# A change to a kernel

A Trainium2 kernel in raw Bass. Each change is traced through the code before it is run; then its result is given, and at the end why.

## The kernel

This version passes the check below. Parts that the changes do not touch are left out, as marked.

~~~python
from contextlib import ExitStack
import numpy as np
import concourse.bass as bass
from concourse import mybir
F32 = mybir.dt.float32
BF16 = mybir.dt.bfloat16
ALU = mybir.AluOpType
ACT = mybir.ActivationFunctionType
AX = mybir.AxisListType
P = 128
B, L = 64, 750
T = 5
D = 256
KC = D // P
NT = 4
BT = B // NT
R = BT * T
N = B * T
C1, K1, S1 = 32, 15, 8
C2, K2, S2 = 64, 7, 4
K3, S3 = 9, 5
TM = P // C1
# ... lines 23 to 46 stand in the diff
        out[name] = (at, n)
        at += n
    return out, at
COL, NCOL = places(COLS)
ROW, NROW = places(ROWS)
CON, NCON = places(CONST)
def tower(nc, a, out):
    with ExitStack() as ctx:
        def sb(name, shape, dt=F32):
            return ctx.enter_context(nc.sbuf_tensor(name, shape, dt))
        sems = {}
        def S(name):
            if name not in sems:
                sems[name] = ctx.enter_context(nc.semaphore(name))
            return sems[name]
        ps = ctx.enter_context(nc.psum_tensor("ps", [P, 8, 512], F32))
        xw = sb("xw", [P, NG, B])
        w1 = sb("w1", [P, NJ, P])
        w2 = sb("w2", [P, 2, P])
# ... lines 66 to 79 stand in the diff
        eb2 = sb("eb2", [E, D])
        cols = sb("cols", [P, NCOL])
        rows = sb("rows", [R, NROW])
        con = sb("con", [P, NCON])
# ... lines 84 to 90 stand in the diff
        def row(name):
            at, n = ROW[name]
            return rows[:, at:at + n]
        def cst(name, p=slice(None)):
            at, n = CON[name]
            return con[p, at:at + n]
        ident = cst("ident")
        ARENA = max(78 * B, 2 * FG * N)
        arena = sb("arena", [P, ARENA])
        H1 = arena[:, 0:25 * B].rearrange("p (u b) -> p u b", b=B)
# ... lines 101 to 109 stand in the diff
        Y = sb("Y", [R, NT, D])
        Z = sb("Z", [R, NT, D])
# ... lines 112 to 122 stand in the diff
        bc = sb("bc", [P, N])
        diag = sb("diag", [R, NT, R])
        st = sb("st", [R, NT, 6])
        mv = sb("mv", [R, NT, 2])
        ve = sb("ve", [R, NT])
        sd = sb("sd", [R, NT])
        rs = sb("rs", [R, NT])
        rt = sb("rt", [R, NT])
# ... lines 131 to 139 stand in the diff
        wsum = sb("wsum", [P, 2])
        wsc = sb("wsc", [P, 2])
        wiv = sb("wiv", [P, 2])
        cwq = sb("cwq", [P, 24])
        lg = sb("lg", [R, NT, E])
        lm = sb("lm", [R, NT])
        oh = sb("oh", [R, NT, E])
        ohT = sb("ohT", [E, N])
        dmask = fq[0:R, 0:E * N].rearrange("p (e i n) -> p e i n", e=E, i=NT)
        mask = arena[:, 0:E * N].rearrange("p (e n) -> p e n", e=E)
# ... lines 150 to 156 stand in the diff
        def _(sp):
            def load(dst, name, sem):
                sp.dma_start(dst, a[name]).then_inc(S(sem), 16)
            load(xw[:], "xw", "ld_x")
            load(w1[:], "w1", "ld_x")
            load(cols[:], "cols", "ld_cols")
            load(con[:], "con", "ld_con")
            load(w2[:], "w2", "ld_w2")
            load(w3[:], "w3", "ld_w3")
            load(w4[:], "w4", "ld_w4")
# ... lines 167 to 177 stand in the diff
                if e >= RING:
                    sp.wait_ge(S("mid_used"), (e - RING + 1) * FG)
                sp.dma_start(ring1[:, e % RING], a["e1"][e]).then_inc(S(f"ld_e{e % RING}"), 16)
                sp.dma_start(ring2[:, e % RING], a["e2"][e]).then_inc(S(f"ld_e{e % RING}"), 16)
            o = out.rearrange("(i b) t d -> (b t) i d", i=NT)
            for i in range(NT):
                sp.wait_ge(S("out_ready"), i + 1)
                sp.dma_start(o[:, i, :], Y[:, i, :]).then_inc(S("stored"), 16)
            sp.wait_ge(S("stored"), 16 * NT)
        @block.gpsimd
        def _(pool):
            n = [0]
            def step(ins):
                n[0] += 1
                ins.then_inc(S("pool_steps"), 1)
            def settle():
                pool.wait_ge(S("pool_steps"), n[0])
            for dst, done in ((H1[:, 0, :], None), (H1[64:128, 24, :], "h1_zeros"), (H2[0:64, 0:4, :], None),
                              (H2[0:64, 28, :], None), (H2[64:128, 0:3, :], None),
                              (H2[64:128, 27:29, :], None), (H3[:, :, 0, :], None), (H3[:, :, 6, :], "h3_zeros")):
                step(nc.gpsimd.memset(dst, 0.0))
# ... lines 199 to 207 stand in the diff
                pool.wait_ge(S("w_scale"), w + 1)
                step(nc.gpsimd.tensor_scalar(src[:], src[:], wsc[:, w:w + 1], ROUND, ALU.mult, ALU.add))
                settle()
                step(nc.gpsimd.tensor_scalar(src[:], src[:], ROUND, 1.0, ALU.subtract, ALU.min))
# ... lines 212 to 214 left out
        def _(act):
            def copy_out(dst, src):
                return nc.scalar.activation(dst, src, ACT.Identity)
            act.wait_ge(S("angles"), 1)
            nc.scalar.activation(cs[:], ang[:], ACT.Sin).then_inc(S("sincos"), 1)
            act.wait_ge(S("ld_cols"), 16)
            act.wait_ge(S("h1_zeros"), 1)
            for j in range(NJ):
                act.wait_ge(S("conv1"), j + 1)
                src = ps[:, j, :].rearrange("p (g b) -> p g b", b=B)
                if j < NJ - 1:
                    nc.scalar.activation(H1[:, 1 + j:23 + j:3, :], src, ACT.Gelu,
                                         bias=col("b1")).then_inc(S("h1"), 1)
                else:
                    nc.scalar.activation(H1[:, 3:22:3, :], src[:, 0:7, :], ACT.Gelu, bias=col("b1"))
                    nc.scalar.activation(H1[0:64, 24, :], src[0:64, 7, :], ACT.Gelu,
                                         bias=col("b1", 0, slice(0, 64))).then_inc(S("h1"), 1)
            act.wait_ge(S("h3_zeros"), 1)
            for q in range(3):
                act.wait_ge(S("conv2"), q + 1)
                src = ps[:, 3 + q, :].rearrange("p (u b) -> p u b", b=B)
                nc.scalar.activation(H2[0:64, 4 + 8 * q:12 + 8 * q, :], src[0:64], ACT.Gelu,
                                     bias=col("b2", 0, slice(0, 64)))
                nc.scalar.activation(H2[64:128, 3 + 8 * q:11 + 8 * q, :], src[64:128], ACT.Gelu,
                                     bias=col("b2", 0, slice(64, 128))).then_inc(S("h2"), 1)
            for m in range(KC):
                act.wait_ge(S("conv3"), m + 1)
                nc.scalar.activation(H3[:, m, 1:6, :], ps[:, 6 + m, 0:N].rearrange("p (t b) -> p t b", b=B),
                                     ACT.Gelu, bias=col("b3", m)).then_inc(S("h3"), 1)
            for m in range(KC):
                act.wait_ge(S("conv4"), m + 1)
                nc.scalar.activation(H4[:, m, :].rearrange("p (b t) -> p t b", t=T),
                                     ps[:, m, 0:N].rearrange("p (t b) -> p t b", b=B),
                                     ACT.Gelu, bias=col("b4", m)).then_inc(S("h4"), 1)
# ... lines 249 to 252 left out
            act.wait_ge(S("ld_f1"), 16)
            nc.scalar.activation(f1q[:], f1[:], ACT.Abs, accum_out=wsum[:, 0:1])
            act.wait_ge(S("ld_f2"), 16)
# ... lines 256 to 262 stand in the diff
                nc.scalar.activation(sd[:], ve[:], ACT.Sqrt).then_inc(S(tag + "_root"), 1)
            def half_T(tag, affine=None):
                act.wait_ge(S(tag + "_turned"), 1)
                if affine:
                    nc.scalar.activation(ZT[:, 0, :], ps[:, 0, 0:N], ACT.Identity, bias=col(affine[1], 0),
                                         scale=col(affine[0], 0)).then_inc(S(tag + "_T"), 1)
                else:
                    copy_out(ZT[:, 0, :], ps[:, 0, 0:N]).then_inc(S(tag + "_T"), 1)
# ... lines 271 to 282 stand in the diff
            for g in range(FG):
                act.wait_ge(S("hid_scaled"), g + 1)
                nc.scalar.activation(hidc[:, g, :], hid[:, g, :], ACT.Identity, bias=col("cb", g),
                                     scale=cwq[:, 3 * g + 1:3 * g + 2]).then_inc(S("tap1"), 1)
# ... lines 287 to 323 stand in the diff
            copy_out(ohT[:], ps[0:E, 3, 0:N]).then_inc(S("oh_T"), 1)
            for e in range(0, E, 2):
                act.wait_ge(S("mask_bc"), e + 1)
                copy_out(mask[:, e, :], ps[:, 4 + e % 4, 0:N]).then_inc(S("mask_a"), 1)
            for u in range(E * FG):
# ... lines 329 to 331 left out
                nc.scalar.activation(mid[:, u % MID, :], ps[:, u % 4, 0:N], ACT.Relu,
                                     bias=col("eb1", u)).then_inc(S("mid_relu"), 1)
            act.wait_ge(S("moe"), 1)
            copy_out(yT[:, 0, :], ps[:, 6, 0:N]).then_inc(S("moe_T"), 1)
        @block.vector
        def _(dve):
            n = [0]
            def step(ins):
                n[0] += 1
                ins.then_inc(S("dve_steps"), 1)
            def settle():
                dve.wait_ge(S("dve_steps"), n[0])
# ... lines 344 to 351 stand in the diff
            settle()
            step(V_.tensor_scalar(trn[:, 0, :], ang[:, 0, :], 1.0 / (2 * PI), 0.25, ALU.mult, ALU.add))
            step(V_.tensor_scalar(trn[:, 1, :], ang[:, 1, :], 1.0 / (2 * PI), None, ALU.mult))
            settle()
            step(V_.tensor_scalar(trn[:], trn[:], ROUND, None, ALU.add))
            settle()
            step(V_.tensor_scalar(trn[:], trn[:], ROUND, None, ALU.subtract))
            settle()
            for c in TURN:
                step(V_.scalar_tensor_tensor(out=ang[:], in0=trn[:], scalar=-c, in1=ang[:],
                                             op0=ALU.mult, op1=ALU.add))
                settle()
# ... lines 364 to 373 stand in the diff
                V_.tensor_tensor(Y[:, 2 * h:2 * h + 2, :], ps[0:R, 2 + h, :].rearrange("p (i d) -> p i d", i=2),
                                 b5, ALU.add).then_inc(S("conv5_biased"), 1)
            dve.wait_ge(S("sincos"), 1)
            dve.wait_ge(S("h5"), 2)
            yv = Y[:].rearrange("p i (h k c) -> p (i h) k c", h=HB, c=2)
# ... lines 379 to 386 stand in the diff
            step(V_.tensor_tensor(zv[:, :, :, 1], yv[:, :, :, 0], sinb, ALU.mult))
            settle()
            step(V_.tensor_tensor(zv[:, :, :, 0], zv[:, :, :, 0], t0, ALU.subtract))
            V_.tensor_tensor(zv[:, :, :, 1], zv[:, :, :, 1], t1, ALU.add).then_inc(S("roped"), 1)
            def inverse_root(tag):
                dve.wait_ge(S(tag + "_root"), 1)
                step(V_.reciprocal(rs[:], sd[:]))
                settle()
                step(V_.tensor_tensor(rt[:], rs[:], rs[:], ALU.mult))
                settle()
                step(V_.tensor_tensor(rt[:], rt[:], ve[:], ALU.mult))
                settle()
                step(V_.tensor_scalar(rt[:], rt[:], -0.5, 1.5, ALU.mult, ALU.add))
# ... lines 400 to 407 left out
            V_.tensor_scalar(cwq[:], cols[:, COL["cw"][0]:COL["cw"][0] + 24], wiv[:, 0:1], None,
                             ALU.mult).then_inc(S("w_scale"), 2)
            dve.wait_ge(S("squares"), 1)
            V_.tensor_scalar(ve[:], ve[:], 1.0 / D, 1e-8, ALU.mult, ALU.add).then_inc(S("rms_var"), 1)
# ... lines 412 to 416 left out
            def layernorm(tag, bias=None, dst=Z):
# ... lines 418 to 423 left out
                V_.tensor_scalar(ve[:], mv[:, :, 1], 1e-5, None, ALU.add).then_inc(S(tag + "_var"), 1)
                dve.wait_ge(S(tag + "_var"), 1)
                inverse_root(tag)
                for i in range(NT):
                    V_.tensor_scalar(dst[:, i, :], X[:, i, :], mv[:, i, 0:1], rs[:, i:i + 1],
                                     ALU.subtract, ALU.mult).then_inc(S(tag + "_z"), 1)
                if bias:
                    dve.wait_ge(S(tag + "_z"), NT)
                    step(V_.tensor_tensor(X[:], X[:], row(bias).unsqueeze(1).to_broadcast([R, NT, D]), ALU.add))
                    settle()
            def half_T(tag, affine=None):
                dve.wait_ge(S(tag + "_turned"), 2)
                if affine:
                    V_.tensor_scalar(ZT[:, 1, :], ps[:, 1, 0:N], col(affine[0], 1), col(affine[1], 1),
# ... lines 438 to 470 stand in the diff
                step(V_.reciprocal(qs[:], amax[:]))
                step(V_.tensor_scalar(iv[:], amax[:], 1.0 / 127.0, None, ALU.mult))
                settle()
                step(V_.tensor_scalar(qs[:], qs[:], 127.0, None, ALU.mult))
                settle()
            def diagonal(sc, tag):
                V_.tensor_tensor(diag[:], ident[0:R, 0:R].unsqueeze(1).to_broadcast([R, NT, R]),
                                 sc[:].unsqueeze(2).to_broadcast([R, NT, R]), ALU.mult).then_inc(S(tag), 1)
            layernorm("ln1")
            dve.wait_ge(S("ln1_z"), NT)
            step(V_.tensor_reduce(amax[:], Z[:], AX.X, ALU.max, apply_absolute_value=True))
# ... lines 482 to 488 left out
            V_.tensor_scalar(Zq[:], Z[:], -128.0, None, ALU.max).then_inc(S("zq"), 1)
# ... lines 490 to 495 left out
            for g in range(FG):
                dve.wait_ge(S("ff1"), g + 1)
                V_.tensor_tensor(hid[:, g, :], ps[:, FFB[g], 0:N], bc[:], ALU.mult).then_inc(S("hid_scaled"), 1)
            dve.wait_ge(S("hid_scaled"), FG)
            for g in range(FG):
# ... lines 501 to 507 left out
                V_.scalar_tensor_tensor(out=dst[:, :, 0:T - 1], in0=src[:, :, 1:T],
                                        scalar=cwq[:, 3 * g + 2:3 * g + 3], in1=dst[:, :, 0:T - 1],
                                        op0=ALU.mult, op1=ALU.add).then_inc(S("conv_done"), 1)
# ... lines 511 to 522 left out
            for g in range(FG):
                step(V_.tensor_tensor(hid[:, g, :], hid[:, g, :], bc[:], ALU.mult))
            settle()
            step(V_.tensor_scalar(hid[:], hid[:], ROUND, None, ALU.add))
            settle()
            step(V_.tensor_scalar(hid[:], hid[:], ROUND, 127.0, ALU.subtract, ALU.min))
            settle()
            V_.tensor_scalar(hq[:], hid[:], -128.0, None, ALU.max).then_inc(S("hq"), 1)
            for i in range(NT):
                dve.wait_ge(S("ff2"), i // 2 + 1)
                step(V_.scalar_tensor_tensor(out=X[:, i, :], in0=ps[0:R, 2 + i // 2, (i % 2) * D:(i % 2 + 1) * D],
# ... lines 534 to 596 stand in the diff
            dve.wait_ge(S("logits"), 1)
            step(V_.tensor_tensor(lg[:], ps[0:R, 2, 0:NT * E].rearrange("p (i e) -> p i e", i=NT),
                                  row("gb").unsqueeze(1).to_broadcast([R, NT, E]), ALU.add))
            settle()
            step(V_.tensor_reduce(lm[:], lg[:], AX.X, ALU.max))
            settle()
            step(V_.tensor_tensor(lg[:], lg[:], lm[:].unsqueeze(2).to_broadcast([R, NT, E]), ALU.is_equal))
            settle()
            step(V_.tensor_tensor(lg[:], lg[:], cst("rank", slice(0, R)).unsqueeze(1).to_broadcast([R, NT, E]),
                                  ALU.mult))
            settle()
            step(V_.tensor_reduce(lm[:], lg[:], AX.X, ALU.max))
            settle()
            V_.tensor_tensor(oh[:], lg[:], lm[:].unsqueeze(2).to_broadcast([R, NT, E]),
                             ALU.is_equal).then_inc(S("onehot"), 1)
            dve.wait_ge(S("onehot"), 1)
            for e in range(E):
                V_.tensor_tensor(dmask[:, e], identb[0:R, 0:R].unsqueeze(1).to_broadcast([R, NT, R]),
                                 oh[:, :, e].unsqueeze(2).to_broadcast([R, NT, R]),
                                 ALU.mult).then_inc(S("mask_diag"), 1)
# ... lines 617 to 619 left out
            dve.wait_ge(S("mask_a"), E // 2)
            dve.wait_ge(S("mask_v"), E // 2)
            for u in range(E * FG):
                dve.wait_ge(S("mid_relu"), u + 1)
                V_.tensor_tensor(mid[:, u % MID, :], mid[:, u % MID, :], mask[:, u // FG, :],
                                 ALU.mult).then_inc(S("mid"), 1)
            dve.wait_ge(S("moe"), 2)
            V_.tensor_copy(yT[:, 1, :], ps[:, 7, 0:N]).then_inc(S("moe_T"), 1)
            for h in range(2):
                dve.wait_ge(S("moe_turned"), h + 1)
                V_.tensor_tensor(Y[:, 2 * h:2 * h + 2, :], ps[0:R, h, :].rearrange("p (i d) -> p i d", i=2),
                                 Y[:, 2 * h:2 * h + 2, :], ALU.add).then_inc(S("out_ready"), 2)
        @block.tensor
        def _(pe):
            mm = nc.tensor.matmul
            pe.wait_ge(S("ld_x"), 32)
            for j in range(NJ):
                mm(ps[:, j, :], w1[:, j, :], xw[:], start=True, stop=True).then_inc(S("conv1"), 1)
            pe.wait_ge(S("ld_w2"), 16)
            pe.wait_ge(S("h1"), NJ)
# ... lines 640 to 646 left out
            pe.wait_ge(S("h2"), 3)
# ... lines 648 to 660 left out
            def token_major(bank, lhs, rhs, sem, nk=KC):
                for i in range(NT):
                    for k in range(nk):
                        ins = mm(ps[0:R, bank + i // 2, (i % 2) * D:(i % 2 + 1) * D],
                                 lhs(k, i), rhs(k), start=(k == 0), stop=(k == nk - 1))
                    if i % 2:
                        ins.then_inc(S(sem), 1)
            def tile(x):
                return lambda k, i: x[:, k, i * R:(i + 1) * R]
            token_major(2, tile(H4), lambda k: w5[:, k, :], "conv5")
            pe.wait_ge(S("ones"), 1)
            pe.wait_ge(S("w_sums"), 1)
            mm(ps[:, 4, 0:2], ones[:], wsum[:], start=True, stop=True).then_inc(S("w_total"), 1)
            def turn(src, tag, wait):
                pe.wait_ge(S("ld_con"), 16)
                for k in range(KC):
                    for i in range(NT):
                        if k == 0:
                            pe.wait_ge(S(wait), i + 1)
# ... lines 680 to 723 stand in the diff
                    ins = nc.tensor.transpose(ps[:, k, :].bitcast(BF16)[:, i * R:(i + 1) * R],
                                              Zq[:, i, k * P:(k + 1) * P], identb[0:R, 0:R])
                ins.then_inc(S("zq_turned"), 1)
            pe.wait_ge(S("iv1_diag"), 1)
            mm(ps[:, 2, 0:N], ones[0:R, :], diag[:], start=True, stop=True).then_inc(S("iv1_bc"), 1)
            pe.wait_ge(S("zq_T"), 2)
            pe.wait_ge(S("w_ternary"), 2)
            for g in range(FG):
                if g >= 5:
                    pe.wait_ge(S("hid_scaled"), g - 4)
                for k in range(KC):
                    ins = mm(ps[:, FFB[g], 0:N], f1q[:, k * FF + g * P:k * FF + (g + 1) * P], ZqT[:, k, :],
# ... lines 736 to 738 left out
            for i in range(NT):
                ins = nc.tensor.transpose(ps[0:R, 0, i * P:(i + 1) * P], mx1[:, i * R:(i + 1) * R], ident)
            ins.then_inc(S("mx1_turned"), 1)
            pe.wait_ge(S("qs2_diag"), 1)
# ... lines 743 to 803 stand in the diff
            for i in range(NT):
                for k in range(KC):
                    ins = mm(ps[0:R, 2, i * E:(i + 1) * E], ZT[:, k, i * R:(i + 1) * R], gw[:, k, :],
# ... lines 807 to 809 left out
            for i in range(NT):
                ins = nc.tensor.transpose(ps[0:E, 3, i * R:(i + 1) * R], oh[:, i, :], ident[0:R, 0:R])
            ins.then_inc(S("oh_turned"), 1)
            for e in range(E):
# ... lines 814 to 816 left out
                mm(ps[:, 4 + e % 4, 0:N], onesb[0:R, :], dmask[:, e], start=True, stop=True).then_inc(S("mask_bc"), 1)
            pe.wait_ge(S("oh_T"), 1)
            pe.wait_ge(S("mask_a"), E // 2)
            pe.wait_ge(S("mask_v"), E // 2)
# ... lines 821 to 823 left out
            for u in range(E * FG + LAG):
                if u < E * FG:
                    e, g = u // FG, u % FG
                    if g == 0:
                        pe.wait_ge(S(f"ld_e{e % RING}"), 32 * (e // RING + 1))
# ... lines 829 to 852 left out
def _turned(w):
    o, i = w.shape
    return np.ascontiguousarray(w.T.reshape(i // P, P, o).transpose(1, 0, 2))
def _halves(v):
    return v.reshape(-1, P).T
def _layout(x):
# ... lines 859 to 870 left out
    for t in range(TM):
        for s in range(2):
            k = t + 4 * s - 1
            if k >= 0:
                w[t, :, s, :, :] = f["L0_tok_w2"][:, :, k].T[:, None, :]
    a["w2"] = w.reshape(P, 2, P)
    w = np.zeros((2, C2, 5, D), np.float32)
    for k in range(K3):
        w[k % 2, :, k // 2, :] = f["L0_tok_w3"][:, :, k].T
    a["w3"] = w.reshape(P, 5, D)
    w = np.zeros((P, KC, 3, P), np.float32)
    for g in range(D // 8):
        m, c = g // 16, (g % 16) * 8
# ... lines 884 to 898 stand in the diff
    a["eb2"] = f["L1_ffn_b2"]
# ... lines 900 to 926 stand in the diff
    return {k: np.ascontiguousarray(v) for k, v in a.items()}
def kernel(**inputs):
# ... lines 929 to 936 left out
    out = nc.dram_tensor("out", (B, T, D), F32, kind="ExternalOutput").ap()
# ... lines 938 to 940 left out
~~~

## The check

Each version is built for the chip and then run in the instruction-level simulator with its race detector on. The run must end, and the outputs must be finite and agree with the reference within bounds. A version can fail by a data race, a semaphore race, a deadlock, NaN or inf, wrong values, a read of memory that it has not written, or a refusal by the build. The simulator fills memory that was never written with NaN and refuses most reads of bytes that still belong to an earlier tile. The race detector takes semaphore waits and drains, with what follows from them, as order. Queue order serves between TensorE's matmuls and transposes, except in the row-tile case below; on another engine it does not order a compute instruction's write after an earlier compute instruction's read, whatever the distance. It also counts as data races, when nothing orders them, two engines on one PSUM bank and 32-partition quadrant, reads included; two matmuls from different row tiles of one tiling mode into one bank and quadrant; and two Pool instructions in which different Q7 cores both read or both write the same 16 partitions, the cores being counted from each operand's start partition. A wait on an engine's compute instruction covers its earlier compute instructions. Most reads of SBUF or PSUM bytes last written under another tensor's name are refused, padding included.

## Change 1, to the kernel above

~~~diff
--- before.py
+++ after.py
@@ -23,24 +23,24 @@
 NG, NJ = 8, 3
 WIN = NJ * TM * S1
 L1, L2 = 94, 24
-HA, DA = 8, 32
-HB, DB = 16, 16
+HA = 8
+HB = 16
+DB = D // HB
 FF = 1024
 FG = FF // P
 E = 8
-RING = 3
+RING = 4
 ROUND = 12582912.0
-BIG = 1e30
 PI = float(np.pi)
 TURN = [6.28125]
 TURN.append(float((np.float32(2 * np.pi - TURN[0]).view(np.uint32) & np.uint32(0xFFFFF000)).view(np.float32)))
 TURN.append(float(np.float32(2 * np.pi - TURN[0] - TURN[1])))
-COLS = [("b1", 1), ("b2", 1), ("b3", 2), ("b4", 2), ("bq0", 2), ("bk0", 2), ("cw", 24), ("cb", 8),
-        ("bq1", 2), ("bk1", 2), ("g1", 2), ("h1", 2), ("bq2", 2), ("bk2", 2), ("g2", 2), ("h2", 2),
+COLS = [("b1", 1), ("b2", 1), ("b3", 2), ("b4", 2), ("cw", 24), ("cb", 8),
+        ("g1", 2), ("h1", 2), ("g2", 2), ("h2", 2),
         ("eb1", 64)]
-ROWS = [("b5", D), ("nw", D), ("bv0", D), ("bo0", D), ("bv1", D), ("bo1", D), ("bv2", D), ("bo2", D),
+ROWS = [("b5", D), ("nw", D), ("bo0", D), ("bo1", D), ("bo2", D),
         ("gb", E), ("fr", 8)]
-CONST = [("ident", P), ("same", R), ("ohq", R), ("ohk", NT * R), ("par", 2), ("tpos", 1), ("rank", E)]
+CONST = [("ident", P), ("tpos", 1), ("rank", E)]
 def places(table):
     at, out = 0, {}
     for name, n in table:
@@ -66,14 +66,13 @@
         w3 = sb("w3", [P, 5, D])
         w4 = sb("w4", [P, KC, 3, P])
         w5 = sb("w5", [P, KC, D])
-        wqkv0 = sb("wqkv0", [P, KC, 3 * D])
-        wo0 = sb("wo0", [P, KC, D])
+        wqkv = [sb(f"wqkv{l}", [P, KC, 2, 3 * P]) for l in range(3)]
+        wo = [sb(f"wo{l}", [P, KC, D]) for l in range(3)]
+        bqkv = sb("bqkv", [P, 3, 3 * P])
         f1 = sb("f1", [P, KC * FF])
         f2 = sb("f2", [P, FG * D])
         fq = sb("fq", [P, 2 * KC * FF], BF16)
         f1q, f2q = fq[:, 0:KC * FF], fq[:, KC * FF:]
-        wA = sb("wA", [P, KC, 4 * D])
-        wB = sb("wB", [P, KC, 4 * D])
         gw = sb("gw", [P, KC, E])
         ring1 = sb("ring1", [P, RING, KC, FF])
         ring2 = sb("ring2", [P, RING, FG, D])
@@ -84,7 +83,6 @@
         identb = sb("identb", [P, P], BF16)
         ones = sb("ones", [P, P])
         onesb = sb("onesb", [P, P], BF16)
-        ohb = sb("ohb", [P, R + NT * R], BF16)
         def col(name, i=0, p=slice(None)):
             at = COL[name][0] + i
             return cols[p, at:at + 1]
@@ -101,9 +99,9 @@
         H2 = arena[:, 25 * B:54 * B].rearrange("p (u b) -> p u b", b=B)
         H3 = arena[:, 54 * B:68 * B].rearrange("p (m u b) -> p m u b", m=KC, b=B)
         H4 = arena[:, 68 * B:78 * B].rearrange("p (m n) -> p m n", m=KC)
-        SC = NT * NT * R
-        prob = [arena[0:R, i * SC:(i + 1) * SC] for i in range(2)]
-        probT = [arena[0:R, (2 + i) * SC:(3 + i) * SC] for i in range(2)]
+        prod = arena[:, 0:T * T * P].rearrange("p (i j f) -> p i j f", i=T, j=T)
+        ropet = arena[0:R, 1024:2048].rearrange("p (c h k) -> p c h k", c=2, k=8)
+        junk = arena[0:R, 0:D]
         hid = arena[:, 0:FG * N].rearrange("p (g n) -> p g n", g=FG)
         hidc = arena[:, FG * N:2 * FG * N].rearrange("p (g n) -> p g n", g=FG)
         X = sb("X", [R, NT, D])
@@ -112,11 +110,9 @@
         Zq = sb("Zq", [R, NT, D], BF16)
         ZT = sb("ZT", [P, KC, N])
         ZqT = sb("ZqT", [P, KC, N], BF16)
-        QT = sb("QT", [P, KC, N])
-        KT = sb("KT", [P, KC, 2, N])
-        V = sb("V", [R, NT, HB, DB + 1])
-        V0 = sb("V0", [R, NT, D])
-        O = sb("O", [R, NT, D])
+        QKV = sb("QKV", [P, T, 3, P])
+        SC = sb("SC", [P, T, T, 8])
+        smax = sb("smax", [P, T, 8])
         OT = sb("OT", [P, KC, N])
         hq = sb("hq", [P, FG, N], BF16)
         mx1 = sb("mx1", [P, N])
@@ -131,9 +127,6 @@
         amax = sb("amax", [R, NT])
         qs = sb("qs", [R, NT])
         iv = sb("iv", [R, NT])
-        smax = sb("smax", [R, HB])
-        rsum = sb("rsum", [R, 2, HB])
-        parb = sb("parb", [P, 2, KC, 2])
         ang = sb("ang", [R, 2, 8])
         trn = sb("trn", [R, 2, 8])
         cs = sb("cs", [R, 2, 8])
@@ -150,7 +143,6 @@
         MID = 4
         mid = arena[:, E * N:(E + MID) * N].rearrange("p (e n) -> p e n", e=MID)
         yT = arena[:, (E + MID) * N:(E + MID + KC) * N].rearrange("p (e n) -> p e n", e=KC)
-        bvv = [sb(f"bvv{li}", [R, 2 * HB, DB]) for li in range(2)]
         FFB = [3, 4, 5, 6, 7, 3, 4, 5]
         block = ctx.enter_context(nc.Block())
         @block.sync
@@ -167,11 +159,14 @@
             load(w5[:], "w5", "ld_w5")
             sp.dma_start(rows[:], a["rows"].partition_broadcast(R)).then_inc(S("ld_rows"), 16)
             load(f1[:], "f1", "ld_f1")
-            load(wqkv0[:], "wqkv0", "ld_qkv0")
-            load(wo0[:], "wo0", "ld_wo0")
+            for h in range(2):
+                sp.dma_start(bqkv[64 * h:64 * h + 64], a["bqkv"][h].partition_broadcast(64)).then_inc(S("ld_bqkv"), 16)
+            load(wqkv[0][:], "wqkv0", "ld_w0")
+            load(wo[0][:], "wo0", "ld_w0")
             load(f2[:], "f2", "ld_f2")
-            load(wA[:], "wA", "ld_wA")
-            load(wB[:], "wB", "ld_wB")
+            for l in (1, 2):
+                load(wqkv[l][:], f"wqkv{l}", f"ld_w{l}")
+                load(wo[l][:], f"wo{l}", f"ld_w{l}")
             load(gw[:], "gw", "ld_gw")
             load(eb2[:], "eb2", "ld_gw")
             for e in range(E):
@@ -199,9 +194,8 @@
                 settle()
                 if done:
                     pool.sem_inc(S(done), 1)
-            nc.gpsimd.memset(ones[:], 1.0)
-            nc.gpsimd.memset(onesb[:], 1.0)
-            step(nc.gpsimd.memset(V[:, :, :, DB:DB + 1], 1.0))
+            step(nc.gpsimd.memset(ones[:], 1.0))
+            step(nc.gpsimd.memset(onesb[:], 1.0))
             settle()
             pool.sem_inc(S("ones"), 1)
             for w, (src, dst) in enumerate(((f1, f1q), (f2, f2q))):
@@ -256,7 +250,7 @@
             nc.scalar.activation(f2q[:], f2[:], ACT.Abs, accum_out=wsum[:, 1:2]).then_inc(S("w_sums"), 1)
             act.wait_ge(S("roped"), 1)
             for i in range(NT):
-                ins = nc.scalar.activation(V0[:, i, :], Z[:, i, :], ACT.Square, accum_out=ve[:, i:i + 1])
+                ins = nc.scalar.activation(junk, Z[:, i, :], ACT.Square, accum_out=ve[:, i:i + 1])
             ins.then_inc(S("squares"), 1)
             def root(tag):
                 act.wait_ge(S(tag + "_var"), 1)
@@ -271,12 +265,11 @@
             root("rms")
             root("ln0")
             half_T("ln0")
-            for m in range(KC):
-                act.wait_ge(S("q0"), m + 1)
-                nc.scalar.activation(QT[:, m, :], ps[:, 2 + m, 0:N], ACT.Identity,
-                                     bias=col("bq0", m)).then_inc(S("q0_T"), 1)
-            act.wait_ge(S("out0"), 1)
-            copy_out(OT[:, 0, :], ps[:, 0, 0:N]).then_inc(S("out0_T"), 1)
+            def attended(l):
+                act.wait_ge(S("mixed"), 2 * l + 1)
+                copy_out(OT[:].rearrange("p h (b t) -> p t h b", t=T)[:, 0:4],
+                         ps[:, 5, :].rearrange("p (t h b) -> p t h b", t=4, h=2)).then_inc(S("mixed_T"), 1)
+            attended(0)
             root("ln1")
             act.wait_ge(S("zq_turned"), 1)
             copy_out(ZqT[:, 0, :], ps[:, 0, :].bitcast(BF16)[:, 0:N]).then_inc(S("zq_T"), 1)
@@ -287,37 +280,17 @@
             for g in range(FG):
                 act.wait_ge(S("conv_done"), g + 1)
                 nc.scalar.activation(hid[:, g, :], hidc[:, g, :], ACT.Silu).then_inc(S("silu"), 1)
-            def softmax_attention(tag):
-                for m in range(KC):
-                    act.wait_ge(S(tag + "_q"), m + 1)
-                    nc.scalar.activation(QT[:, m, :], ps[:, 2 + m, 0:N], ACT.Identity,
-                                         bias=col("bq" + tag[-1], m)).then_inc(S(tag + "_q_T"), 1)
-                def exps(i):
-                    act.wait_ge(S(tag + "_less"), i + 1)
-                    nc.scalar.activation(prob[i % 2], prob[i % 2], ACT.Exp,
-                                         scale=DB ** -0.5).then_inc(S(tag + "_exp"), 1)
-                def turned(i):
-                    act.wait_ge(S(tag + "_ptr"), i + 1)
-                    if i >= 2:
-                        act.wait_ge(S(tag + "_av"), i - 1)
-                    copy_out(probT[i % 2].rearrange("p (k n) -> p k n", k=4)[:, 0:3, :],
-                             ps[0:R, 4 * (i % 2):4 * (i % 2) + 3, 0:4 * R]).then_inc(S(tag + "_pT"), 1)
-                    copy_out(probT[i % 2].rearrange("p (k n) -> p k n", k=4)[:, 3, :],
-                             ps[0:R, 4 * (i % 2) + 3, 0:4 * R]).then_inc(S(tag + "_pT"), 1)
-                exps(0)
-                for i in range(NT):
-                    if i + 1 < NT:
-                        exps(i + 1)
-                    turned(i)
-                act.wait_ge(S(tag + "_oturned"), 1)
-                copy_out(OT[:, 0, :], ps[:, 0, 0:N]).then_inc(S(tag + "_o_T"), 1)
+            def softmax_attention(l):
+                act.wait_ge(S("less"), l)
+                nc.scalar.activation(SC[:], SC[:], ACT.Exp, scale=DB ** -0.5).then_inc(S("exp"), 1)
+                attended(l)
             root("ln2")
             half_T("ln2")
-            softmax_attention("att1")
+            softmax_attention(1)
             root("pre")
             root("ln3")
             half_T("ln3", ("g1", "h1"))
-            softmax_attention("att2")
+            softmax_attention(2)
             root("ln4")
             half_T("ln4", ("g2", "h2"))
             act.wait_ge(S("oh_turned"), 1)
@@ -344,8 +317,6 @@
             V_ = nc.vector
             dve.wait_ge(S("ld_con"), 16)
             V_.tensor_copy(identb[:], ident).then_inc(S("const_bf"), 1)
-            V_.tensor_copy(ohb[:, 0:R], cst("ohq")).then_inc(S("const_bf"), 1)
-            V_.tensor_copy(ohb[:, R:], cst("ohk")).then_inc(S("const_bf"), 1)
             dve.wait_ge(S("ld_rows"), 16)
             for s in range(2):
                 step(V_.tensor_scalar(ang[:, s, :], row("fr"), cst("tpos", slice(0, R)), None, ALU.mult))
@@ -364,10 +335,6 @@
             step(V_.tensor_scalar(ang[:, 0, :], ang[:, 0, :], PI / 2, None, ALU.add))
             settle()
             V_.tensor_scalar(ang[:], ang[:], 3.1415925, -3.1415925, ALU.min, ALU.max).then_inc(S("angles"), 1)
-            dve.wait_ge(S("ld_cols"), 16)
-            for li, nm in enumerate(("bk1", "bk2")):
-                for m in range(KC):
-                    step(V_.tensor_scalar(parb[:, li, m, :], cst("par"), col(nm, m), None, ALU.mult))
             b5 = row("b5").unsqueeze(1).to_broadcast([R, 2, D])
             for h in range(2):
                 dve.wait_ge(S("conv5"), h + 1)
@@ -379,8 +346,7 @@
             zv = Z[:].rearrange("p i (h k c) -> p (i h) k c", h=HB, c=2)
             cosb = cs[:, 0, :].unsqueeze(1).to_broadcast([R, NT * HB, 8])
             sinb = cs[:, 1, :].unsqueeze(1).to_broadcast([R, NT * HB, 8])
-            t0 = O[:].rearrange("p i d -> p (i d)")[:, 0:512].rearrange("p (h k) -> p h k", k=8)
-            t1 = O[:].rearrange("p i d -> p (i d)")[:, 512:1024].rearrange("p (h k) -> p h k", k=8)
+            t0, t1 = ropet[:, 0], ropet[:, 1]
             step(V_.tensor_tensor(t0, yv[:, :, :, 1], sinb, ALU.mult))
             step(V_.tensor_tensor(t1, yv[:, :, :, 1], cosb, ALU.mult))
             step(V_.tensor_tensor(zv[:, :, :, 0], yv[:, :, :, 0], cosb, ALU.mult))
@@ -438,33 +404,56 @@
                                      ALU.mult, ALU.add).then_inc(S(tag + "_T"), 1)
                 else:
                     V_.tensor_copy(ZT[:, 1, :], ps[:, 1, 0:N]).then_inc(S(tag + "_T"), 1)
-            def add_out(sem, banks, nxt):
+            def add_out(sem, before, banks):
                 for h in range(2):
-                    dve.wait_ge(S(sem), h + 1)
+                    dve.wait_ge(S(sem), before + h + 1)
                     step(V_.tensor_tensor(X[:, 2 * h:2 * h + 2, :],
                                           ps[0:R, banks + h, :].rearrange("p (i d) -> p i d", i=2),
                                           X[:, 2 * h:2 * h + 2, :], ALU.add))
                 settle()
             layernorm("ln0", "bo0")
             half_T("ln0")
-            for m in range(KC):
-                dve.wait_ge(S("k0"), m + 1)
-                V_.tensor_scalar(KT[:, m, 0, :], ps[:, 4 + m, 0:N], col("bk0", m), None,
-                                 ALU.add).then_inc(S("k0_T"), 1)
-            for h in range(2):
-                dve.wait_ge(S("v0"), h + 1)
-                V_.tensor_tensor(V0[:, 2 * h:2 * h + 2, :], ps[0:R, 6 + h, :].rearrange("p (i d) -> p i d", i=2),
-                                 row("bv0").unsqueeze(1).to_broadcast([R, 2, D]),
-                                 ALU.add).then_inc(S("v0_sb"), 1)
-            for c in range(2):
-                dve.wait_ge(S("s0"), c + 1)
-                V_.tensor_tensor(prob[c].rearrange("p (k u q) -> p k u q", k=4, u=4),
-                                 ps[0:R, 4 * c:4 * c + 4, 0:4 * R].rearrange("p k (u q) -> p k u q", u=4),
-                                 cst("same", slice(0, R)).unsqueeze(1).unsqueeze(1).to_broadcast([R, 4, 4, R]),
-                                 ALU.mult).then_inc(S("s0_sb"), 1)
-            dve.wait_ge(S("out0"), 2)
-            V_.tensor_copy(OT[:, 1, :], ps[:, 1, 0:N]).then_inc(S("out0_T"), 1)
-            add_out("o0", 2, None)
+            def attention(l, heads, bank_out):
+                hh = heads // 2
+                dh = D // heads
+                for t in range(T):
+                    dve.wait_ge(S("qkv"), T * l + t + 1)
+                    step(V_.tensor_tensor(QKV[:, t].rearrange("p c f -> p (c f)"), ps[:, t, 0:3 * P], bqkv[:, l, :],
+                                          ALU.add))
+                settle()
+                for i in range(T):
+                    step(V_.tensor_tensor(prod[:, i], QKV[:, i, 0:1, :].to_broadcast([P, T, P]),
+                                          QKV[:, :, 1, :], ALU.mult))
+                settle()
+                sc = SC[:, :, :, 0:hh]
+                scf = SC[:].rearrange("p i j h -> p (i j h)")[:, 0:T * T * hh]
+                scv = scf.rearrange("p (i j h) -> p i j h", i=T, j=T)
+                step(V_.tensor_reduce(scf, prod.rearrange("p i j f -> p (i j f)")
+                                      .rearrange("p (x d) -> p x d", d=dh), AX.X, ALU.add))
+                settle()
+                if l:
+                    step(V_.tensor_reduce(smax[:], scv.rearrange("p i j h -> p i h j"), AX.X, ALU.max))
+                    settle()
+                    V_.tensor_tensor(scv, scv, smax[:].unsqueeze(2).to_broadcast([P, T, T, hh]),
+                                     ALU.subtract).then_inc(S("less"), 1)
+                    dve.wait_ge(S("exp"), l)
+                    step(V_.tensor_reduce(smax[:], scv.rearrange("p i j h -> p i h j"), AX.X, ALU.add))
+                    settle()
+                    step(V_.reciprocal(smax[:], smax[:]))
+                    settle()
+                    step(V_.tensor_tensor(scv, scv, smax[:].unsqueeze(2).to_broadcast([P, T, T, hh]), ALU.mult))
+                    settle()
+                for i in range(T):
+                    V_.tensor_tensor(prod[:, i].rearrange("p j (h d) -> p j h d", h=hh),
+                                     QKV[:, :, 2, :].rearrange("p j (h d) -> p j h d", h=hh),
+                                     scv[:, i].unsqueeze(3).to_broadcast([P, T, hh, dh]),
+                                     ALU.mult).then_inc(S("weighted"), 1)
+                dve.wait_ge(S("mixed"), 2 * l + 2)
+                V_.tensor_copy(OT[:].rearrange("p h (b t) -> p h b t", t=T)[:, :, :, 4],
+                               ps[:, 6, 0:P].rearrange("p (h b) -> p h b", h=2)).then_inc(S("mixed_T"), 1)
+                add_out("projected", 2 * l, bank_out)
+            dve.wait_ge(S("ld_bqkv"), 32)
+            attention(0, HA, 0)
             def act_scale(tag):
                 step(V_.tensor_scalar(amax[:], amax[:], 1e-5, None, ALU.max))
                 settle()
@@ -534,63 +523,16 @@
                                              scalar=iv[:, i:i + 1], in1=X[:, i, :],
                                              op0=ALU.mult, op1=ALU.add))
             settle()
-            def softmax_attention(tag, li):
-                nm = "bk1" if li == 0 else "bk2"
-                for m in range(KC):
-                    dve.wait_ge(S(tag + "_k"), m + 1)
-                    for par in range(2):
-                        ins = V_.tensor_scalar(KT[:, m, par, :], ps[:, 4 + m, 0:N], con[:, CON["par"][0] + par:CON["par"][0] + par + 1],
-                                               parb[:, li, m, par:par + 1], ALU.mult, ALU.add)
-                    ins.then_inc(S(tag + "_k_T"), 1)
-                for h in range(2):
-                    dve.wait_ge(S(tag + "_v"), h + 1)
-                    V_.tensor_tensor(V[:, 2 * h:2 * h + 2, :, 0:DB].rearrange("p i h d -> p (i h) d"),
-                                     ps[0:R, 6 + h, :].rearrange("p (x d) -> p x d", d=DB),
-                                     bvv[li][:], ALU.add).then_inc(S(tag + "_v_sb"), 1)
-                def less_max(i):
-                    dve.wait_ge(S(tag + "_s"), i + 1)
-                    s = ps[0:R, 4 * (i % 2):4 * (i % 2) + 4, 0:4 * R].rearrange("p k (u n) -> p k u n", u=4)
-                    if i >= 1:
-                        dve.wait_ge(S(tag + "_less"), i)
-                    step(V_.tensor_reduce(smax[:].rearrange("p (k u) -> p k u", k=4), s, AX.X, ALU.max))
-                    settle()
-                    if i >= 2:
-                        dve.wait_ge(S(tag + "_ptr"), i - 1)
-                    V_.tensor_tensor(prob[i % 2].rearrange("p (k u n) -> p k u n", k=4, u=4), s,
-                                     smax[:].rearrange("p (k u) -> p k u", k=4).unsqueeze(3).to_broadcast([R, 4, 4, R]),
-                                     ALU.subtract).then_inc(S(tag + "_less"), 1)
-                def normalise(i):
-                    dve.wait_ge(S(tag + "_av"), i + 1)
-                    av = ps[0:R, 4 * (i % 2), 0:HB * (DB + 1)].rearrange("p (h d) -> p h d", h=HB)
-                    step(V_.reciprocal(rsum[:, i % 2, :], av[:, :, DB]))
-                    settle()
-                    V_.tensor_tensor(O[:, i, :].rearrange("p (h d) -> p h d", h=HB), av[:, :, 0:DB],
-                                     rsum[:, i % 2, :].unsqueeze(2).to_broadcast([R, HB, DB]),
-                                     ALU.mult).then_inc(S(tag + "_o"), 1)
-                less_max(0)
-                less_max(1)
-                for i in range(NT):
-                    normalise(i)
-                    if i + 2 < NT:
-                        less_max(i + 2)
-                dve.wait_ge(S(tag + "_oturned"), 2)
-                V_.tensor_copy(OT[:, 1, :], ps[:, 1, 0:N]).then_inc(S(tag + "_o_T"), 1)
-                add_out(tag + "_wo", 2, None)
-            for li in range(2):
-                for h in range(2):
-                    step(V_.tensor_copy(bvv[li][:].rearrange("p (i h) d -> p i (h d)", i=2)[:, h, :],
-                                        row("bv%d" % (li + 1))))
-            settle()
             layernorm("ln2", "bo1")
             half_T("ln2")
-            softmax_attention("att1", 0)
+            attention(1, HB, 0)
             step(V_.tensor_copy(Y[:], X[:]))
             settle()
             layernorm("pre", dst=X)
             dve.wait_ge(S("pre_z"), NT)
             layernorm("ln3", "bo2")
             half_T("ln3", ("g1", "h1"))
-            softmax_attention("att2", 1)
+            attention(2, HB, 0)
             step(V_.tensor_tensor(Y[:], Y[:], X[:], ALU.add))
             layernorm("ln4")
             half_T("ln4", ("g2", "h2"))
@@ -680,44 +622,27 @@
                         ins = nc.tensor.transpose(ps[:, k, i * R:(i + 1) * R], src[:, i, k * P:(k + 1) * P],
                                                   ident[0:R, 0:R])
                     ins.then_inc(S(tag), 1)
-            def project(w, at, bank, sem):
-                for m in range(KC):
+            turn(Z, "ln0_turned", "ln0_z")
+            def attention(l, ln):
+                pe.wait_ge(S(f"ld_w{l}"), 32)
+                pe.wait_ge(S(ln + "_T"), 2)
+                for t in range(T):
                     for k in range(KC):
-                        ins = mm(ps[:, bank + m, 0:N], w[:, k, at + m * P:at + (m + 1) * P], ZT[:, k, :],
-                                 start=(k == 0), stop=(k == 1))
-                    ins.then_inc(S(sem), 1)
-            turn(Z, "ln0_turned", "ln0_z")
-            pe.wait_ge(S("ld_qkv0"), 16)
-            pe.wait_ge(S("ln0_T"), 2)
-            project(wqkv0, 0, 2, "q0")
-            project(wqkv0, D, 4, "k0")
-            token_major(6, tile(ZT), lambda k: wqkv0[:, k, 2 * D:3 * D], "v0")
-            pe.wait_ge(S("q0_T"), 2)
-            pe.wait_ge(S("k0_T"), 2)
-            for c in range(2):
-                if c == 1:
-                    pe.wait_ge(S("v0_sb"), 2)
-                for ti in range(2):
-                    i = 2 * c + ti
-                    for m in range(KC):
-                        for h in range(4):
-                            ins = mm(ps[0:R, 4 * c + h, (2 * ti + m) * R:(2 * ti + m + 1) * R],
-                                     KT[32 * h:32 * h + 32, m, 0, i * R:(i + 1) * R],
-                                     QT[32 * h:32 * h + 32, m, i * R:(i + 1) * R], start=True, stop=True)
-                ins.then_inc(S("s0"), 1)
-            pe.wait_ge(S("s0_sb"), 2)
-            for m in range(KC):
-                for i in range(NT):
-                    for h in range(4):
-                        ins = mm(ps[32 * h:32 * h + 32, m, i * R:(i + 1) * R],
-                                 V0[:, i, (4 * m + h) * DA:(4 * m + h + 1) * DA],
-                                 prob[i // 2][:, (4 * h + 2 * (i % 2) + m) * R:(4 * h + 2 * (i % 2) + m + 1) * R],
-                                 start=True, stop=True)
-                ins.then_inc(S("out0"), 1)
-            pe.wait_ge(S("ld_wo0"), 16)
-            pe.wait_ge(S("out0_T"), 2)
-            token_major(2, tile(OT), lambda k: wo0[:, k, :], "o0")
-            pe.wait_ge(S("const_bf"), 3)
+                        for h in range(2):
+                            ins = mm(ps[64 * h:64 * h + 64, t, 0:3 * P], ZT[:, k, t:N:T], wqkv[l][:, k, h, :],
+                                     start=(k == 0), stop=(k == 1))
+                    ins.then_inc(S("qkv"), 1)
+                for i in range(T):
+                    pe.wait_ge(S("weighted"), T * l + i + 1)
+                    for j in range(T):
+                        ins = mm(ps[:, 5 + i // 4, (i % 4) * P:(i % 4 + 1) * P], prod[:, i, j, :], ident,
+                                 start=(j == 0), stop=(j == T - 1))
+                    if i >= 3:
+                        ins.then_inc(S("mixed"), 1)
+                pe.wait_ge(S("mixed_T"), 2 * l + 2)
+                token_major(0, tile(OT), lambda k: wo[l][:, k, :], "projected")
+            attention(0, "ln0")
+            pe.wait_ge(S("const_bf"), 1)
             pe.wait_ge(S("zq"), 1)
             for k in range(KC):
                 for i in range(NT):
@@ -743,61 +668,10 @@
             mm(ps[:, 1, 0:N], ones[0:R, :], diag[:], start=True, stop=True).then_inc(S("qs2_bc"), 1)
             pe.wait_ge(S("hq"), 1)
             token_major(2, tile(hq), lambda k: f2q[:, k * D:(k + 1) * D], "ff2", FG)
-            def softmax_attention(tag, ln, w):
-                turn(Z, ln + "_turned", ln + "_z")
-                pe.wait_ge(S(ln + "_T"), 2)
-                project(w, 0, 2, tag + "_q")
-                project(w, D, 4, tag + "_k")
-                token_major(6, tile(ZT), lambda k: w[:, k, 2 * D:3 * D], tag + "_v")
-                pe.wait_ge(S(tag + "_q_T"), 2)
-                pe.wait_ge(S(tag + "_k_T"), 2)
-                def scores(i):
-                    s = 4 * (i % 2)
-                    if i == 1:
-                        pe.wait_ge(S(tag + "_v_sb"), 2)
-                    if i >= 2:
-                        pe.wait_ge(S(tag + "_o"), i - 1)
-                    for h in range(4):
-                        r = slice(32 * h, 32 * h + BT)
-                        mm(ps[0:R, s + h, 0:4 * R], ohb[r, 0:R], ohb[r, R:R + 4 * R], start=True, stop=True)
-                    for m in range(KC):
-                        for h in range(4):
-                            r = slice(32 * h, 32 * h + 32)
-                            ins = mm(ps[0:R, s + h, 2 * m * R:2 * (m + 1) * R], QT[r, m, i * R:(i + 1) * R],
-                                     KT[r, m, :, i * R:(i + 1) * R], start=False, stop=True,
-                                     skip_group_check=True)
-                    ins.then_inc(S(tag + "_s"), 1)
-                def values(i):
-                    s = 4 * (i % 2)
-                    pe.wait_ge(S(tag + "_exp"), i + 1)
-                    for j in range(HB):
-                        ins = nc.tensor.transpose(ps[0:R, s + j // 4, (j % 4) * R:(j % 4 + 1) * R],
-                                                  prob[i % 2][:, j * R:(j + 1) * R], ident[0:R, 0:R])
-                    ins.then_inc(S(tag + "_ptr"), 1)
-                    pe.wait_ge(S(tag + "_pT"), 2 * (i + 1))
-                    for j in range(HB):
-                        h = 2 * (j // 4) + j % 2 + 8 * (j % 4 // 2)
-                        ins = mm(ps[0:R, s, h * (DB + 1):(h + 1) * (DB + 1)], probT[i % 2][:, j * R:(j + 1) * R],
-                                 V[:, i, h, :], start=True, stop=True)
-                    ins.then_inc(S(tag + "_av"), 1)
-                scores(0)
-                scores(1)
-                for i in range(NT):
-                    values(i)
-                    if i + 2 < NT:
-                        scores(i + 2)
-                pe.wait_ge(S(tag + "_o"), NT)
-                for k in range(KC):
-                    for i in range(NT):
-                        ins = nc.tensor.transpose(ps[:, k, i * R:(i + 1) * R], O[:, i, k * P:(k + 1) * P],
-                                                  ident[0:R, 0:R])
-                    ins.then_inc(S(tag + "_oturned"), 1)
-                pe.wait_ge(S(tag + "_o_T"), 2)
-                token_major(2, tile(OT), lambda k: w[:, k, 3 * D:4 * D], tag + "_wo")
-            pe.wait_ge(S("ld_wA"), 16)
-            softmax_attention("att1", "ln2", wA)
-            pe.wait_ge(S("ld_wB"), 16)
-            softmax_attention("att2", "ln3", wB)
+            turn(Z, "ln2_turned", "ln2_z")
+            attention(1, "ln2")
+            turn(Z, "ln3_turned", "ln3_z")
+            attention(2, "ln3")
             turn(Z, "ln4_turned", "ln4_z")
             pe.wait_ge(S("ld_gw"), 32)
             pe.wait_ge(S("ln4_T"), 2)
@@ -884,15 +758,19 @@
         w[c:c + 8, m, :, c:c + 8] = f["L0_tok_w4"][g * 8:g * 8 + 8].transpose(1, 2, 0)
     a["w4"] = w
     a["w5"] = _turned(f["L0_tok_w5"][:, :, 0])
-    by_head = np.arange(D).reshape(DA, HA).T.ravel()
-    qkv = np.concatenate([f["L0_attn_w_qkv"][s * D + by_head] for s in range(3)], 0)
-    bqkv = [f["L0_attn_b_qkv"][s * D + by_head] for s in range(3)]
-    a["wqkv0"] = _turned(qkv)
+    by_head = np.arange(D).reshape(D // HA, HA).T.ravel()
+    a0 = f["L0_attn_w_qkv"].reshape(3, D, D)[:, by_head]
+    b0 = f["L0_attn_b_qkv"].reshape(3, D)[:, by_head]
+    qkv = [a0, np.stack([f["L1_attn_W" + c] for c in "qkv"]), np.stack([f["L1_ffn_w" + c].T for c in "qkv"])]
+    bias = [b0, np.stack([f["L1_attn_b" + c] for c in "qkv"]), np.stack([f["L1_ffn_b" + c] for c in "qkv"])]
+    for l in range(3):
+        a[f"wqkv{l}"] = qkv[l].reshape(3, 2, P, KC, P).transpose(4, 3, 1, 0, 2).reshape(P, KC, 2, 3 * P)
+    a["bqkv"] = np.stack(bias).reshape(3, 3, 2, P).transpose(2, 0, 1, 3).reshape(2, 3, 3 * P)
     a["wo0"] = _turned(f["L0_attn_w_o"])
+    a["wo1"] = _turned(f["L1_attn_Wo"])
+    a["wo2"] = _turned(f["L1_ffn_wo"].T)
     a["f1"] = _turned(f["L0_ffn_w1"]).reshape(P, -1)
     a["f2"] = _turned(f["L0_ffn_w2"]).reshape(P, -1)
-    a["wA"] = np.concatenate([_turned(f["L1_attn_W" + c]) for c in "qkvo"], 2)
-    a["wB"] = np.concatenate([_turned(f["L1_ffn_w" + c].T) for c in "qkvo"], 2)
     a["gw"] = _turned(f["L1_ffn_gate_w"].T)
     a["e1"] = np.ascontiguousarray(f["L1_ffn_w1"].reshape(E, KC, P, FF).transpose(0, 2, 1, 3))
     a["e2"] = np.ascontiguousarray(f["L1_ffn_w2"].reshape(E, FG, P, D).transpose(0, 2, 1, 3))
@@ -900,27 +778,20 @@
     c = {
         "b1": np.tile(f["L0_tok_b1"], TM)[:, None], "b2": np.tile(f["L0_tok_b2"], 2)[:, None],
         "b3": _halves(f["L0_tok_b3"]), "b4": _halves(f["L0_tok_b4"]),
-        "bq0": _halves(bqkv[0]), "bk0": _halves(bqkv[1]),
         "cw": f["L0_ffn_conv_w"].reshape(FG, P, 3).transpose(1, 0, 2).reshape(P, 24),
         "cb": _halves(f["L0_ffn_conv_b"]),
-        "bq1": _halves(f["L1_attn_bq"]), "bk1": _halves(f["L1_attn_bk"]),
         "g1": _halves(f["L1_ffn_ln1_g"]), "h1": _halves(f["L1_ffn_ln1_b"]),
-        "bq2": _halves(f["L1_ffn_bq"]), "bk2": _halves(f["L1_ffn_bk"]),
         "g2": _halves(f["L1_ffn_ln2_g"]), "h2": _halves(f["L1_ffn_ln2_b"]),
         "eb1": _halves(f["L1_ffn_b1"]),
     }
     a["cols"] = np.concatenate([c[n] for n, _ in COLS], 1)
-    r = {"b5": f["L0_tok_b5"], "nw": f["L0_tok_norm_w"], "bv0": bqkv[2], "bo0": f["L0_attn_b_o"],
-         "bv1": f["L1_attn_bv"], "bo1": f["L1_attn_bo"], "bv2": f["L1_ffn_bv"], "bo2": f["L1_ffn_bo"],
+    r = {"b5": f["L0_tok_b5"], "nw": f["L0_tok_norm_w"], "bo0": f["L0_attn_b_o"],
+         "bo1": f["L1_attn_bo"], "bo2": f["L1_ffn_bo"],
          "gb": f["L1_ffn_gate_b"], "fr": f["L0_tok_rope_freqs"]}
     a["rows"] = np.concatenate([r[n] for n, _ in ROWS])
     p = np.arange(P)
-    q = np.arange(R)
     con = {
-        "ident": np.eye(P), "same": (p[:, None] // T == q[None] // T) * 1.0,
-        "ohq": (p[:, None] % 32 == q[None] // T) * 1.0,
-        "ohk": np.tile((p[:, None] % 32 != q[None] // T) * -BIG, (1, NT)),
-        "par": np.stack([(p // DB % 2 == 0), (p // DB % 2 == 1)], 1) * 1.0,
+        "ident": np.eye(P),
         "tpos": (p % T)[:, None] * 1.0, "rank": np.tile(E - np.arange(E), (P, 1)) * 1.0,
     }
     a["con"] = np.concatenate([con[n] for n, _ in CONST], 1).astype(np.float32)
~~~

### Trace

1. Hunks, in order.
   - Constants: `RING` 3→4; `DA`, `BIG` and the bias columns, rows and masks go.
   - Weights: `wqkv`/`wo` become lists of three and `bqkv` is added; `wA`, `wB` and `ohb` go.
   - Arena: `prod`, `ropet` and `junk` replace `prob`/`probT`.
   - Tiles: `QKV`, `SC`, `smax` replace `QT`, `KT`, `V`, `V0`, `O`; `parb`, `rsum`, `bvv` go.
   - Sync: loads on `ld_bqkv`, `ld_w0..2`. Pool: `ones`/`onesb` memsets become steps.
   - ACT: squares go to `junk`; `attended`, and `softmax_attention` with `less`/`exp`.
   - DVE: `ld_cols` wait and two `const_bf` copies go; new `attention` with `qkv`, `weighted`, `mixed`, `mixed_T`, `projected`.
   - PE: new `attention`, banks 0-4 for QKV, 5-6 for the mix, 0-1 for the projection.
   - Host layout: matching arrays.

2. Space, bytes per partition. Rings add 2·8192 = 16384. Weights: 18432+6144+4608 against 6144+2048+16384 gives +4608. Removed tiles: V 4352, QT 2560, KT 5120, V0 4096, O 4096, ohb 800, bvv 4096, small ones 224, together 25344. Added: QKV 7680, SC 800, smax 160, together 8640. Tables lose 48+3072+1928 = 5048. Net 16384+4608−25344+8640−5048 = −760, so the total shrinks before padding.

3. Ring. At e=4 the sync queue waits `mid_used` ≥ (4−4+1)·8 = 8, expert 0's eight units; at e=7 it waits 32. PE waits `32 * (e // RING + 1)`: 32 for e=0..3, 64 for e=4..7, two loads of 16 per expert. The second pair is issued only after the slot's use, so the counts cannot mix. The line that increments `mid_used` is left out, but the formula is the same.

4. Loads. `ld_w{l}` is waited at 32 and `ld_bqkv` at 32, in each case the full total of two DMAs, so partial counts cannot satisfy them. `bqkv[64*h:64*h+64]` is [64,3,384]; the source `a["bqkv"][h]` is [3,384], broadcast. Both halves are written before DVE waits 32.

5. Does DVE still know `cols` has landed? The removed `dve.wait_ge(S("ld_cols"), 16)` preceded the `cwq` read of `cols`. DVE waits `conv5` first. That follows PE's convolutions, which wait ACT's `h1`; ACT waited `ld_cols` before its first Gelu. The order therefore follows. `const_bf` is now 1 and PE waits 1; `ohb` has no reader left.

6. Pool. Both memsets now count in `n`, so `settle()` waits for both before `sem_inc(S("ones"))`. The column of ones in `V` has no reader left.

7. Host layout. `qkv[l].reshape(3,2,P,KC,P).transpose(4,3,1,0,2)` gives (p, k, half, c, f), matching `wqkv[l][:, k, h, :]` with 384 columns. The bias becomes (half, layer, c·f), matching `bqkv[:, l, :]`. `by_head` is the former permutation. The query, key and value of a head lie in one half: 4 heads of 32, or 8 of 16.

8. QKV matmuls. Token n = 5b+t, so `ZT[:, k, t:N:T]` has 64 columns. For t=0, k=0: h=0 writes partitions 0-63 of bank 0 with start, h=1 partitions 64-127 with start; k=1 accumulates each. Does h=1's start erase h=0's bits? The Trainium skill's PSUM page puts the zero region at the bank times the quadrants written, so h=1 clears only quadrants 2 and 3. K is 128 for both, so there is one row tile, and 384 columns fit a bank. Clean.

9. Old readers of these banks. Banks 0-1 hold the turned `ZT`; PE waits `ln_T` ≥ 2, covering the ACT and DVE copies. For l=0, banks 2-3 held conv5, read by DVE before `ln0_z`; bank 5 held conv2, read by ACT before `h2`. For l=1 the FF readers on DVE precede `ln2_z`. While DVE reads bank t, PE writes t+1.

10. DVE arithmetic. At l=0, t=0..4 wait `qkv` 1..5; at l=2, 11..15. `settle()` separates QKV, products and reduction. `prod` has 3200 elements; the reduction gives 100 for dh=32 and 200 for dh=16, the capacity of `SC`. `smax.unsqueeze(2)` gives (i, 1, h), broadcast over j. Three free dimensions match the Trainium skill's layout of three 3-D patterns. The reduction over `p i h j` returns [P,5,8].

11. Softmax. `less` reaches l=1, then 2; ACT exponentiates `SC` in place; DVE waits `exp` 1, then 2. May the second reduction overwrite `smax` while the subtract reads it? The subtract carries `less`, ACT waits it, and DVE waits `exp`, so that closes. Layer 0 has neither scale nor softmax, as its former code had none. The first reduction is settled before `weighted` overwrites `prod`.

12. Mix. `mm(..., prod[:, i, j, :], ident)` sums the five transposes, giving feature rows and (half, batch) columns. i=0..3 fill bank 5, i=4 bank 6. `mixed` rises after i=3 and i=4: 1,2 / 3,4 / 5,6. ACT waits 1,3,5 and reads bank 5 while PE writes bank 6; DVE waits 2,4,6 and reads bank 6. Groups in bank 5 are sequential, so each start comes after the previous sum is complete. ACT writes t=0..3 of `OT`, DVE t=4, disjoint addresses. PE waits `mixed_T` 2,4,6.

13. Reuse. Projection into banks 0-1 follows `mixed_T`, after every QKV read. `projected` reaches 2l+2, and `add_out` waits 2l+1 and 2l+2. The next layer's QKV, SC and prod writes follow DVE's wait on `mixed`, which follows PE's wait on every `weighted`. The reuse as `hid` follows the same wait. No wait lacks its increments, and the engine orders agree, so no cycle appears.

14. Arena aliases. `ropet` at 1024-2047 overlaps H1 (0-1599) and H2 (1600-3455). DVE writes it after `conv5`, and PE's earlier reads are covered. `junk` at 0-255 follows `roped`. `prod` overlaps both, but DVE waits `squares`, and ACT had waited `roped`. All carry the name `arena`.

15. `junk`: four activations write the same 256 columns with no wait between; the old code had `V0[:, i, :]`. Is that a race? No read of `junk` follows, and each accumulator goes to its own `ve[:, i:i+1]`, so values are safe. These are four writes on one engine, with no write after an earlier read of those bytes; the Trainium skill gives ScalarE a strict FIFO queue. That states issue order, not by itself completion order, and the check's text names write-after-read as what such a queue fails to order. The question stays partly open.

16. Weighing. Shapes, banks, counts and space all close. The riskiest new access is the repeated write to `junk`. `ins.then_inc(S("squares"), 1)` covers all four before another engine touches those bytes, but it does not order the four among themselves. If the detector demands a wait there, the failure is a data race; otherwise nothing traced stops the version. The forecast is a pass, with that reservation.

Verdict before the run: it passes the check (chance of passing: 60 in 100).

### Result

The version failed with a semaphore race.

~~~text
SemaphoreRace: SP (I-69) increments semaphore 103:ld_w2 from 16 to 32 and is not ordered after PE (I-1091)'s wait for it >= 16, which can be met by SP (I-56) (incremented it to 16) and also by this update: on hardware the wait may pass after either.
~~~

## Trying a fix

The message names one semaphore, `ld_w2`, raised twice by SP: I-56 takes it from 0 to 16 and I-69 from 16 to 32. The PE wait I-1091 is for 16, as in `pe.wait_ge(S("ld_w2"), 16)`. The first increment belongs to `load(w2[:], "w2", "ld_w2")`. The change's `f"ld_w{l}"` gives the same name at `l = 2`, and `S` returns the existing semaphore, so the load of `wqkv[2]` adds to it, unordered with that wait. The loads of `w2`, `wqkv[2]` and `wo[2]` total 48, so attention's wait for 32 does not guarantee `wo[2]` either. The attention loads need names of their own. Raising counts would leave the mixed totals. Layers 0 and 1 have no printed clash, but share the PE wait's name pattern, so all three are renamed.

~~~diff
--- before.py
+++ after.py
@@ -162,10 +162,10 @@
             for h in range(2):
                 sp.dma_start(bqkv[64 * h:64 * h + 64], a["bqkv"][h].partition_broadcast(64)).then_inc(S("ld_bqkv"), 16)
-            load(wqkv[0][:], "wqkv0", "ld_w0")
-            load(wo[0][:], "wo0", "ld_w0")
+            load(wqkv[0][:], "wqkv0", "ld_att0")
+            load(wo[0][:], "wo0", "ld_att0")
             load(f2[:], "f2", "ld_f2")
             for l in (1, 2):
-                load(wqkv[l][:], f"wqkv{l}", f"ld_w{l}")
-                load(wo[l][:], f"wo{l}", f"ld_w{l}")
+                load(wqkv[l][:], f"wqkv{l}", f"ld_att{l}")
+                load(wo[l][:], f"wo{l}", f"ld_att{l}")
             load(gw[:], "gw", "ld_gw")
             load(eb2[:], "eb2", "ld_gw")
@@ -625,5 +625,5 @@
             turn(Z, "ln0_turned", "ln0_z")
             def attention(l, ln):
-                pe.wait_ge(S(f"ld_w{l}"), 32)
+                pe.wait_ge(S(f"ld_att{l}"), 32)
                 pe.wait_ge(S(ln + "_T"), 2)
                 for t in range(T):
~~~

`ld_w2` now receives only the 16 of the convolution weights, and each `ld_att` semaphore receives exactly the 32 that PE awaits, covering both weight tensors of its layer. One more semaphore is allocated and no tensor changes size. The main risk is a second fault that this message hid, above all the four unordered writes of `junk` on ScalarE. They are writes without an intervening read, so a pass remains more likely than not. Chance of passing: 73 in 100.

The patched version failed with a data race.

~~~text
RaceCondition: Single-core race (core 0)
WRITE(arena) without proper synchronization with prior op WRITE(arena) which is Activation instruction #20, but this WRITE is only synchronized with Activation instructions through #17.
Prior Instruction I-178 : ACT Activation wait:S[roped]>=1 out=[dt.float32@arena_set:[[5120, 80], [1, 256]], dt.float32@ve_set:[[4, 80], [1, 1]]] in=[dt.float32@Z_set:[[1024, 80], [1, 256]], 0, 1, 0] func=ActivationFunctionType.Square 
Current Instruction I-179 : ACT Activation out=[dt.float32@arena_set:[[5120, 80], [1, 256]], dt.float32@ve_set+1:[[4, 80], [1, 1]]] in=[dt.float32@Z_set+256:[[1024, 80], [1, 256]], 0, 1, 0] func=ActivationFunctionType.Square 
~~~

### A second try, on top of the first

The first fault is gone: `ld_w2` is no longer named, and the data race it hid now shows. The prior instruction I-178 and the current I-179 are Square activations that write the same 256 columns of `arena`, from its start, while `ve_set` becomes `ve_set+1` and `Z_set` becomes `Z_set+256`. They are turns `i = 0` and `i = 1` of the loop whose `V0[:, i, :]` the change replaced by `junk`. I-178 is Activation instruction #20, and I-179 is synchronized only through #17. The queue does not order the two writes. Turns 2 and 3 repeat the slip. Each turn needs its own bytes or a wait. Four blocks of 256 columns take `arena` 0-1023, end where `ropet` begins, and restore the old separation with no further semaphore.

~~~diff
--- before.py
+++ after.py
@@ -102,5 +102,5 @@
         prod = arena[:, 0:T * T * P].rearrange("p (i j f) -> p i j f", i=T, j=T)
         ropet = arena[0:R, 1024:2048].rearrange("p (c h k) -> p c h k", c=2, k=8)
-        junk = arena[0:R, 0:D]
+        junk = arena[0:R, 0:NT * D].rearrange("p (i d) -> p i d", i=NT)
         hid = arena[:, 0:FG * N].rearrange("p (g n) -> p g n", g=FG)
         hidc = arena[:, FG * N:2 * FG * N].rearrange("p (g n) -> p g n", g=FG)
@@ -251,5 +251,5 @@
             act.wait_ge(S("roped"), 1)
             for i in range(NT):
-                ins = nc.scalar.activation(junk, Z[:, i, :], ACT.Square, accum_out=ve[:, i:i + 1])
+                ins = nc.scalar.activation(junk[:, i, :], Z[:, i, :], ACT.Square, accum_out=ve[:, i:i + 1])
             ins.then_inc(S("squares"), 1)
             def root(tag):
~~~

The four squares write disjoint columns. The wider `junk` overlaps only `H1`, whose writes and PE reads precede `conv5`, and so `roped`, on which ACT waits. It misses `ropet`, and `prod` is written after `squares`, whose last increment covers all four. Space is unchanged. Attention's own rewrites of `smax`, `SC`, `prod` and `OT` each have a settle or a semaphore chain between them. A fault in left-out lines or in values could still show. Chance of passing: 82 in 100.

The patched version passed the check.

The patched version passed the check; it was not run on a chip. The first patched run bears out the rename at layer 2, where `ld_w2` clashed; the names of layers 0 and 1 had no clash to cure. The second bears out the split of `junk`. Both faults are cured: the semaphore and the bytes are no longer shared, no wait is added, and no overlap or part of the change is given up. "The wider `junk` overlaps only `H1`" is false: it also overlaps `prod`, `hid` and `mask`.

## Why change 1 failed

For a wait for at least a count, an uncounted increment that could meet the wait in place of a counted one is safe only when ordered after the wait or after the increments that the wait counted; the printed loads give neither. Before the change, the later weights used `ld_wA` and `ld_wB`, so `ld_w2` had one increment.

A chip can be harmed. The Trainium skill's DMA page says two in-flight DMAs sharing a semaphore can fill a count before the earlier one has landed, so PE could read stale `w2`.

The second fault has its rule in the run: two ScalarE writes to the same bytes need a wait or an explicit drain between them. The former slices of `V0` kept them apart. Nothing reads `junk`, so the order of these writes changes no output: the split removes an overlap that the check refuses, not a wrong value.

The trace in hindsight. Step 4 went wrong. It said "`ld_w{l}` is waited at 32 and `ld_bqkv` at 32, in each case the full total of two DMAs", which holds for `ld_bqkv` but not for `ld_w2`. It took the expanded names as fresh, although `load(w2[:], "w2", "ld_w2")` was printed in the same sync block.

Step 13's "No wait lacks its increments" looked for missing increments, not for surplus ones, so step 16's claim that the counts close did not hold. Step 1 listed `ld_w0..2` without comparing it with existing names.

Step 15 found the four overlapping writes to `junk` but left the question partly open, and step 16 named the data race that they would bring. The first try's run settled it: the detector refuses them, though no read follows. The patched version gives each write its own slice, `junk[:, i, :]`.

To carry over. When a change builds semaphore names with an f-string over a name-keyed cache, expand every name and compare it with the existing ones, then total all increments per name against each wait. For a wait for at least a count, a surplus increment is safe when it is ordered after the wait or after the increments that the wait counted. For DMA loads in flight together on one semaphore, a wait for less than their full total is a chip hazard as well as a checker one. Outside TensorE, give repeated writes to a scratch area their own bytes, or a wait or an explicit drain between them; the check asks for one of these even when nothing reads them.
